# A change to a kernel

A Trainium2 kernel in raw Bass. Each change is traced through the code before it is run; then its result is given, and at the end why.

## The inputs

From the reference program:

~~~python
kernel_name = 'mk_conv_seq_d4_conv_nhwc512_r4_6b8c22'
~~~

The reference program's inputs, by name, type and shape:

~~~text
x: float32 [8, 16, 16, 128]
L0_conv_gn_gamma: float32 [128]
L0_conv_gn_beta: float32 [128]
L0_conv_wq: float32 [128, 128]
L0_conv_bq: float32 [128]
L0_conv_wk: float32 [128, 128]
L0_conv_bk: float32 [128]
L0_conv_wv: float32 [128, 128]
L0_conv_bv: float32 [128]
L1_conv_Wq: float32 [128, 16]
L1_conv_bq: float32 [16]
L1_conv_Wk: float32 [128, 16]
L1_conv_bk: float32 [16]
L1_conv_Wv: float32 [128, 128]
L1_conv_bv: float32 [128]
L1_conv_gamma: float32 [1]
L2_conv_Wb: float32 [128, 16]
L2_conv_Wc: float32 [128, 16]
L2_conv_Wd: float32 [128, 128]
L2_conv_gamma: float32 [1]
L3_conv_w_q: float32 [128, 128]
L3_conv_b_q: float32 [128]
L3_conv_w_k: float32 [128, 128]
L3_conv_b_k: float32 [128]
L3_conv_w_v: float32 [128, 128]
L3_conv_b_v: float32 [128]
L3_conv_w_o: float32 [128, 128]
L3_conv_b_o: float32 [128]
~~~

## The kernel

This version passes the check below. Parts that the changes do not touch are left out, as marked.

~~~python
import numpy as np
import concourse.bass as bass
from concourse import mybir
from contextlib import ExitStack
IMAGES, SIDE, C = 8, 16, 128
TOK = SIDE * SIDE
TILES = TOK // 128
GROUPS = 16
GN_EPS = 1e-3
DQK = C // 8
HEADS, DH = 8, 16
PSIDE = SIDE // 2
PTOK = PSIDE * PSIDE
HKEY = PTOK // HEADS
KEYS = HKEY * HEADS
STRIPS, STRIP = 4, 32
HALVES = HEADS // STRIPS
HTOK = TOK // HEADS
PAIRS = HEADS // 2
BANKS = 8
BLK_ROWS = 128 // SIDE
HALF = IMAGES // 2
BIG = float(2 ** 100)
PARTS = 3
def constants():
    n = np.full(PSIDE, 3.0)
    n[-1] = 2.0
    f = {"ident": np.eye(128), "group_avg": np.kron(np.eye(GROUPS), np.full((C // GROUPS,) * 2, GROUPS / C)),
         "inv_count": np.broadcast_to((1.0 / np.outer(n, n)).reshape(1, PTOK), (128, PTOK))}
    left, right = np.zeros((128, 128)), np.zeros((128, 128))
    rows = np.kron(np.eye(BLK_ROWS), np.ones((1, SIDE)))
    left[:BLK_ROWS], left[BLK_ROWS] = rows, 1.0
    right[:BLK_ROWS], right[BLK_ROWS] = rows * BIG, -BIG
    chunk = np.zeros((128, HEADS * 2 * PTOK))
    for part in range(PARTS):
        chunk[STRIP * part:STRIP * part + HEADS] = np.kron(np.eye(HEADS), np.ones((1, 2 * PTOK)))
    b = {"mask_left": left, "mask_right": right, "chunk_of": chunk}
    return {k: v.astype(np.float32) for k, v in f.items()}, {k: v.astype(np.float32) for k, v in b.items()}
def arrange(i):
    def column(v):
        out = np.zeros((128, 1), np.float32)
        out[:v.shape[0], 0] = v
        return out
    def everywhere(v):
        return np.broadcast_to(v.reshape(1, -1), (128, v.size))
    def strips(w):
        out = np.zeros((w.shape[0], HEADS, STRIP), np.float32)
        out[:, :, 0:DH] = w.reshape(-1, HEADS, DH)
        return out.reshape(w.shape[0], HALVES * 128)
    def pair(k, v):
        both = np.stack([k.reshape(-1, HEADS, DH), v.reshape(-1, HEADS, DH)], axis=2)
        return np.repeat(both[:, :, None], STRIPS, axis=2)
# ... lines 53 to 57 left out
    bkv3 = np.zeros((128, 128), np.float32)
    for part in range(PARTS):
        bkv3[STRIP * part:STRIP * part + HEADS] = pair(i["L3_conv_b_k"], i["L3_conv_b_v"]).reshape(HEADS, 128)
    return [
        {"w0q": i["L0_conv_wq"], "w0k": i["L0_conv_wk"], "w0v": i["L0_conv_wv"],
         "gn_gamma": column(i["L0_conv_gn_gamma"]), "gn_beta": column(i["L0_conv_gn_beta"]),
         "bq0": column(i["L0_conv_bq"]), "bk0": column(i["L0_conv_bk"]), "bv0": column(i["L0_conv_bv"]),
         "bq1": column(i["L1_conv_bq"]), "bk1": column(i["L1_conv_bk"]), "bv1": column(i["L1_conv_bv"]),
         "gamma1": everywhere(i["L1_conv_gamma"]), "gamma2": everywhere(i["L2_conv_gamma"]), "bq3": bq3.T},
        {"w1qk": qk1, "w1v": i["L1_conv_Wv"], "w2qk_turned": turned2, "w2v": i["L2_conv_Wd"]},
        {"w3q": strips(i["L3_conv_w_q"]), "w3o": i["L3_conv_w_o"], "bo3": everywhere(i["L3_conv_b_o"]), "bkv3": bkv3,
         "w3kv": pair(i["L3_conv_w_k"], i["L3_conv_w_v"]).reshape(128, HEADS * 128)},
    ]
def build(nc, x, packs, out):
    f32, bf16 = mybir.dt.float32, mybir.dt.bfloat16
    ALU, ACT, AX = mybir.AluOpType, mybir.ActivationFunctionType, mybir.AxisListType
    x_v = x.rearrange("b (t a) w c -> (a w) b t c", t=TILES)
    out_v = out.rearrange("b (t a) w c -> b (a w) t c", t=TILES)
    ctx = ExitStack()
    with ctx:
        def sb(name, shape, dt=f32):
            return ctx.enter_context(nc.sbuf_tensor(name, shape, dt))
        def sem(name):
            return ctx.enter_context(nc.semaphore(name))
        CONST_F, CONST_B, W0, W12, W3 = range(5)
        packed = [sb(f"packed{n}", [128, ap.shape[1]], bf16 if n == CONST_B else f32) for n, (ap, _) in enumerate(packs)]
        part = {name: packed[n][:, a:b] for n, (_, where) in enumerate(packs) for name, (a, b) in where.items()}
        ident, group_avg, inv_count = part["ident"], part["group_avg"], part["inv_count"]
        mask_l, mask_r = part["mask_left"][0:BLK_ROWS + 1, :], part["mask_right"][0:BLK_ROWS + 1, :]
        chunk_of = part["chunk_of"][0:STRIP * PARTS, :]
        bkv3 = part["bkv3"][0:STRIP * PARTS, :]
# ... lines 89 to 91 left out
        x_in = [x_all[:, g] for g in range(IMAGES)]
        xT = [sb(f"xT{g}", [128, TOK]) for g in range(IMAGES)]
        qT = [sb(f"qT{g}", [128, 2, TOK]) for g in range(IMAGES)]
# ... lines 95 to 100 left out
        stats = sb("stats", [128, IMAGES, 2, 3])
        means = sb("means", [128, IMAGES])
        spread = sb("spread", [128, IMAGES, 2])
        scale_gn, shift_gn = sb("scale_gn", [128, IMAGES]), sb("shift_gn", [128, IMAGES])
        var_gn, neg_half = sb("var_gn", [128, IMAGES]), sb("neg_half", [128, HALF])
        warm = sb("warm", [128, 1])
        poolT = [sb(f"poolT{i}", [128, 2, PSIDE, PSIDE]) for i in range(IMAGES // 2)]
        kdiag = [sb(f"kdiag{i}", [128, STRIPS, 2 * HEADS * KEYS]) for i in range(IMAGES // 2)]
        vdiag = [sb(f"vdiag{i}", [128, 2 * HEADS, 2, DH + 1]) for i in range(IMAGES // 2)]
        q2v = [probT[g][:, 1, :] for g in range(IMAGES)]
        poolW = [prob[g][:, 0, 0:SIDE * PSIDE].rearrange("p (h w) -> p h w", w=PSIDE) for g in range(IMAGES)]
        o_tok, oT, y = v, [qT[g][:, 0, :] for g in range(IMAGES)], x_in
        bank = [ctx.enter_context(nc.psum_tensor(f"bank{b}", [128, 512], f32)) for b in range(BANKS)]
        steps = [("norm", 0, 0), ("qk", 0, 4), ("v", 0, 4), ("scores", 0, 4), ("scale", 0, 3), ("probT", 0, 3), ("o", 0, 3)]
        for layer in (1, 2):
            steps += [("qkv", layer, 3), ("scores", layer, 3), ("scale", layer, 2), ("probT", layer, 3), ("o", layer, 2)]
        steps += [("pool", 3, 0), ("kv", 3, 3), ("q", 3, 1), ("vd", 3, 2), ("scores3", 3, 1), ("probT3", 3, 4), ("pv", 3, 3),
                  ("oT", 3, 3), ("y", 3, 2)]
        due, start = [], 0
        for n, (kind, layer, distance) in enumerate(steps):
            start += distance
            for g in range(IMAGES):
                if kind not in ("kv", "vd"):
                    due.append((start + g, -n, kind, layer, g))
                elif g % 2:
                    due.append((start + g, -n, kind, layer, g - 1))
        sequence = [task[2:] for task in sorted(due)]
        sequence.insert(sequence.index(("qkv", 1, 0)), ("setup", 1, 0))
        sequence.insert(sequence.index(("scores", 2, 0)), ("setup", 2, 0))
        order = [("xT", 0, 0), ("xT", 0, 2)]
        order += [("group mean", 0, 0), ("xT", 0, 4), ("group var", 0, 0), ("xT", 0, 6)]
        order += [("group mean", 0, HALF), ("group var", 0, HALF), ("w2g", 2, 0)]
        parts_of = {"kv": ("kv0", "kv1"), "scores3": ("scores0", "scores1"), "probT3": ("probT0", "probT1"),
                    "norm": (), "scale": (), "pool": (), "setup": ()}
        for step, layer, g in sequence:
            order += [(kind, layer, g) for kind in parts_of.get(step, (step,))]
        place = {tile: n for n, tile in enumerate(order)}
        filled = [sem(f"filled{b}") for b in range(BANKS)]
        drained = [sem(f"drained{b}") for b in range(BANKS)]
        def psum(kind, layer, g=0):
            return bank[place[kind, layer, g] % BANKS]
        def filled_by(kind, layer, g=0):
            return filled[place[kind, layer, g] % BANKS], 1
        def drained_by(kind, layer, g=0):
            return drained[place[kind, layer, g] % BANKS], 1
        def count(kind, layer, g=0):
            return place[kind, layer, g] // BANKS + 1
        def wait_filled(eng, kind, layer, g=0):
            eng.wait_ge(filled[place[kind, layer, g] % BANKS], count(kind, layer, g))
        def wait_drained(eng, kind, layer, g=0):
            eng.wait_ge(drained[place[kind, layer, g] % BANKS], count(kind, layer, g))
        def view(ap, n):
            return ap.rearrange("p (n f) -> p n f", n=n)
        s_packed = [sem(f"packed_loaded{n}") for n in range(len(packs))]
        s_x = [sem(f"x_loaded{g}") for g in range(IMAGES)]
        s_y = sem("y_stored")
        s_half, s_zero, s_ones, s_bkv = sem("half_set"), sem("zeros_set"), sem("ones_set"), sem("kv_bias_step")
        s_gated, s_bias = sem("gates_applied"), sem("biases_scaled")
        s_norm, s_moments, s_rstd, s_factors, s_normed = (sem(n) for n in (
            "norm_step", "channel_moments", "inverse_deviations", "norm_factors", "x_normed"))
        s_qk1 = sem("qk1_ready")
        s_max, s_inv, s_scaled0, s_scaled1 = (sem(n) for n in ("max_ready", "inv_ready", "prob0_scaled", "prob1_scaled"))
        s_pool = sem("pool_step")
        s_strips, s_max3, s_exp3, s_inv3 = sem("kdiag_strips"), sem("max3_ready"), sem("exp3_ready"), sem("inv3_ready")
        def nth(step, layer, g):
            return [(s, l, n) for s, l, n in sequence if s == step].index((step, layer, g)) + 1
        def keys_of(layer):
            return 128 if layer == 1 else TOK
        def kv_strip(g, k, b):
            at, half = slice(STRIP * b, STRIP * b + STRIP), HEADS // 2
            to = kdiag[g // 2][at, b, :].rearrange("p (j c m) -> p c j m", c=HEADS, m=HKEY)[:, half * k:half * k + half, :, :]
            return to, psum(f"kv{k}", 3, g)[at, :].rearrange("p (c j m) -> p c j m", c=half, m=HKEY)
        POOL_STEPS = 5
        KV_BIAS_STEPS = 1 + PARTS * (PARTS - 1)
        DVE_STRIPS = 2
        EARLY, LATE = 2, 2
        block = ctx.enter_context(nc.Block())
        def clear_kdiag(eng, g):
            at = slice(g % 2 * HEADS * KEYS, (g % 2 + 1) * HEADS * KEYS)
            eng.memset(kdiag[g // 2][:, :, at], 0.0).then_inc(s_zero, 1)
        @block.sync
        def _(sp):
            for g in range(0, IMAGES, 4):
                sp.dma_start(x_all[:, g:g + 2], x_v[:, g:g + 2]).then_inc(s_x[g], 16)
            sp.dma_start(packed[W12][:, :], packs[W12][0]).then_inc(s_packed[W12], 16)
            sp.dma_start(packed[CONST_B][:, :], packs[CONST_B][0]).then_inc(s_packed[CONST_B], 16)
            for g in range(IMAGES):
                wait_drained(sp, "y", 3, g)
                sp.dma_start(out_v[g], y[g][:, :, :]).then_inc(s_y, 16)
            sp.wait_ge(s_y, 16 * IMAGES)
        @block.gpsimd
        def _(pool):
            nc.gpsimd.memset(neg_half[:, :], -0.5).then_inc(s_half, 1)
            pool.wait_ge(s_half, 1)
            for g in range(EARLY, IMAGES - LATE):
                clear_kdiag(nc.gpsimd, g)
            for n in range(2):
                wait_drained(pool, "group var", 0, n * HALF)
                at = slice(n * HALF, (n + 1) * HALF)
                nc.gpsimd.tensor_tensor(var_gn[:, at], var_gn[:, at], neg_half[:, :], ALU.pow).then_inc(s_rstd, 1)
            pool.wait_ge(s_packed[W12], 16)
            pool.wait_ge(s_packed[W0], 16)
            for w, gate in (("w1v", "gamma1"), ("w2v", "gamma2")):
                nc.gpsimd.tensor_scalar(part[w], part[w], part[gate], None, ALU.mult).then_inc(s_gated, 1)
            for step, layer, g in sequence:
                if step == "scale":
                    pool.wait_ge(s_inv, nth("scale", layer, g))
                    p = prob[g][:, 1, 0:keys_of(layer)]
                    nc.gpsimd.tensor_tensor(p, p, inv[g][:, 1, 0:1].broadcast_to([128, keys_of(layer)]), ALU.mult)\
                        .then_inc(s_scaled1, 1)
                if step == "setup" and layer == 1:
                    for late in range(IMAGES - LATE, IMAGES):
                        clear_kdiag(nc.gpsimd, late)
                    for i in range(IMAGES // 2):
                        nc.gpsimd.memset(vdiag[i][:, :, :, :], 0.0).then_inc(s_zero, 1)
                if step == "pool":
                    wait_drained(pool, "o", 2, g)
                    xi = xT[g][:, :].rearrange("p (h w) -> p h w", w=SIDE)
                    w, p = poolW[g], poolT[g // 2][:, g % 2, :, :]
                    first = g * POOL_STEPS
                    nc.gpsimd.tensor_tensor(w[:, :, :], xi[:, :, 0::2], xi[:, :, 1::2], ALU.add).then_inc(s_pool, 1)
                    pool.wait_ge(s_pool, first + 1)
                    nc.gpsimd.tensor_tensor(w[:, :, 0:PSIDE - 1], w[:, :, 0:PSIDE - 1], xi[:, :, 2::2], ALU.add)\
                        .then_inc(s_pool, 1)
                    pool.wait_ge(s_pool, first + 2)
                    nc.gpsimd.tensor_tensor(p, w[:, 0::2, :], w[:, 1::2, :], ALU.add).then_inc(s_pool, 1)
                    pool.wait_ge(s_pool, first + 3)
                    nc.gpsimd.tensor_tensor(p[:, 0:PSIDE - 1, :], p[:, 0:PSIDE - 1, :], w[:, 2::2, :], ALU.add).then_inc(s_pool, 1)
                    pool.wait_ge(s_pool, first + 4)
                    nc.gpsimd.tensor_tensor(p, p, view(inv_count, PSIDE), ALU.mult).then_inc(s_pool, 1)
        @block.scalar
        def _(act):
            act.dma_start(packed[CONST_F][:, :], packs[CONST_F][0]).then_inc(s_packed[CONST_F], 16)
            for g in range(2, IMAGES, 4):
                act.dma_start(x_all[:, g:g + 2], x_v[:, g:g + 2]).then_inc(s_x[g], 16)
            act.dma_start(packed[W0][:, :], packs[W0][0]).then_inc(s_packed[W0], 16)
            act.dma_start(packed[W3][:, :], packs[W3][0]).then_inc(s_packed[W3], 16)
            def normalise(g):
                wait_filled(act, "xT", 0, g - g % 2)
                act.wait_ge(s_factors, g // HALF + 1)
                last = nc.scalar.activation(xT[g][:, :], view(psum("xT", 0, g - g % 2)[:, :], 2)[:, g % 2, :], ACT.Identity,
                                            bias=shift_gn[:, g:g + 1], scale=scale_gn[:, g:g + 1])
                last.then_inc(*(drained_by("xT", 0, g - 1) if g % 2 else (s_normed, 1)))
            def values(layer, g):
                kind = "v" if layer == 0 else "qkv"
                wait_filled(act, kind, layer, g)
                ps = psum(kind, layer, g)
                if layer == 0:
                    last = nc.scalar.activation(v[g][:, :, :], view(ps[:, 0:TOK], TILES), ACT.Copy)
                elif layer == 1:
                    act.wait_ge(s_qk1, g + 1)
                    last = nc.scalar.activation(v[g][:, :, :], view(ps[:, TOK:], TILES), ACT.Copy)
                else:
                    last = nc.scalar.activation(q2v[g], ps[:, :], ACT.Copy)
                last.then_inc(*drained_by(kind, layer, g))
            def exponentials(layer, g):
                keys = keys_of(layer)
                act.wait_ge(s_max, nth("scores", layer, g))
                for t in range(TILES):
                    last = nc.scalar.activation(prob[g][:, t, 0:keys], psum("scores", layer, g)[:, keys * t:keys * t + keys],
                                                ACT.Exp, bias=negmax[g][:, t, 0:1], accum_out=total[g][:, t:t + 1])
                last.then_inc(*drained_by("scores", layer, g))
            def kv_strips(g):
                for k in range(2):
                    wait_filled(act, f"kv{k}", 3, g)
                    for b in range(DVE_STRIPS, STRIPS):
                        if b == STRIPS - 1:
                            act.wait_ge(s_strips, g + k + 1)
                        last = nc.scalar.activation(*kv_strip(g, k, b), ACT.Copy)
                    last.then_inc(*drained_by(f"kv{k}", 3, g))
            def queries3(g):
                wait_filled(act, "q", 3, g)
                for a in range(HALVES):
                    last = nc.scalar.activation(qT[g][:, a, :], psum("q", 3, g)[:, TOK * a:TOK * a + TOK], ACT.Identity,
                                                bias=part["bq3"][:, a:a + 1], scale=float(DH) ** -0.5)
                last.then_inc(*drained_by("q", 3, g))
            def values3(g):
                wait_filled(act, "vd", 3, g)
                ps = psum("vd", 3, g)[:, 0:2 * PAIRS * STRIP].rearrange("p (i e) -> p i e", e=STRIP)
                vd = vdiag[g // 2][:, :, :, :].rearrange("p (i two) c e -> p i two c e", two=2)
                for c2 in range(2):
                    for odd in range(2):
                        last = nc.scalar.activation(vd[KEYS * c2:KEYS * c2 + KEYS, :, odd, c2, 0:DH],
                                                    ps[KEYS * odd:KEYS * odd + KEYS, :, DH:], ACT.Copy)
                last.then_inc(*drained_by("vd", 3, g))
            act.wait_ge(s_packed[CONST_F], 16)
            nc.scalar.activation(warm[:, :], ident[:, 0:1], ACT.Exp)
            for step, layer, g in sequence:
# ... lines 289 to 294 left out
                if step == "probT":
                    wait_filled(act, "probT", layer, g)
                    keys = TILES * keys_of(layer)
                    nc.scalar.activation(probT[g][:, 0, 0:keys], psum("probT", layer, g)[:, 0:keys], ACT.Copy)\
                        .then_inc(*drained_by("probT", layer, g))
                if step == "kv":
                    if g == 0:
                        act.wait_ge(s_zero, IMAGES + IMAGES // 2)
                    kv_strips(g)
                if step == "q":
                    if g == 0:
                        act.wait_ge(s_bias, 2)
                    queries3(g)
                if step == "vd":
                    values3(g)
                if step == "scores3":
                    for t in range(TILES):
                        wait_drained(act, f"scores{t}", 3, g)
                        nc.scalar.activation(prob[g][:, t, :], prob[g][:, t, :], ACT.Exp).then_inc(s_exp3, 1)
                if step == "probT3":
                    for t in range(TILES):
                        wait_filled(act, f"probT{t}", 3, g)
                        nc.scalar.activation(probT[g][:, t, :], psum(f"probT{t}", 3, g)[:, :], ACT.Copy)\
                            .then_inc(*drained_by(f"probT{t}", 3, g))
                if step == "oT":
                    wait_filled(act, "oT", 3, g)
                    nc.scalar.activation(oT[g], psum("oT", 3, g)[:, 0:TOK], ACT.Copy).then_inc(*drained_by("oT", 3, g))
        @block.vector
        def _(dve):
            steps = [0]
            def link(ins):
                ins.then_inc(s_norm, 1)
                steps[0] += 1
                dve.wait_ge(s_norm, steps[0])
            def moments(g):
                wait_filled(dve, "xT", 0, g - g % 2)
                nc.vector.bn_stats(stats[:, g, :, :], view(psum("xT", 0, g - g % 2)[:, :], 2)[:, g % 2, :]).then_inc(s_moments, 1)
            def deviations(g):
                at = slice(g, g + HALF)
                wait_filled(dve, "group mean", 0, g)
                link(nc.vector.tensor_scalar(means[:, at], psum("group mean", 0, g)[:, 0:HALF], 0.5, None, ALU.mult))
                link(nc.vector.tensor_tensor(spread[:, at, :], stats[:, at, :, 1],
                                             means[:, at].unsqueeze(2).broadcast_to([128, HALF, 2]), ALU.subtract))
                link(nc.vector.tensor_tensor(spread[:, at, :], spread[:, at, :], spread[:, at, :], ALU.mult))
                nc.vector.scalar_tensor_tensor(out=spread[:, at, :], in0=stats[:, at, :, 2], scalar=2.0 / TOK, in1=spread[:, at, :],
                                               op0=ALU.mult, op1=ALU.add).then_inc(*drained_by("group mean", 0, g))
            def variances(g):
                at = slice(g, g + HALF)
                wait_filled(dve, "group var", 0, g)
                nc.vector.tensor_scalar(var_gn[:, at], psum("group var", 0, g)[:, 0:HALF], 0.5, GN_EPS, ALU.mult, ALU.add)\
                    .then_inc(*drained_by("group var", 0, g))
            def factors(g):
                at = slice(g, g + HALF)
                dve.wait_ge(s_packed[W0], 16)
                dve.wait_ge(s_rstd, g // HALF + 1)
                link(nc.vector.tensor_scalar(scale_gn[:, at], var_gn[:, at], part["gn_gamma"], None, ALU.mult))
                link(nc.vector.tensor_tensor(means[:, at], means[:, at], scale_gn[:, at], ALU.mult))
                nc.vector.tensor_scalar(shift_gn[:, at], means[:, at], -1.0, part["gn_beta"], ALU.mult, ALU.add).then_inc(s_factors, 1)
            def prepare():
                nc.vector.tensor_scalar(part["bv1"], part["bv1"], part["gamma1"], None, ALU.mult).then_inc(s_bias, 1)
                nc.vector.tensor_scalar(part["bq3"], part["bq3"], float(DH) ** -0.5, None, ALU.mult).then_inc(s_bias, 1)
                dve.wait_ge(s_packed[W3], 16)
                nc.vector.tensor_copy(bkv3_parts[:, :], bkv3).then_inc(s_bkv, 1)
                done = 1
                for k in range(1, PARTS):
                    for at in (slice(STRIP * p, STRIP * p + STRIP) for p in range(k, PARTS)):
                        dve.wait_ge(s_bkv, done)
                        nc.vector.tensor_tensor(bkv3[at], bkv3[at], bkv3_parts[at, :], ALU.subtract).then_inc(s_bkv, 1)
                        dve.wait_ge(s_bkv, done + 1)
                        nc.vector.tensor_copy(bkv3_parts[at, :], bkv3[at]).then_inc(s_bkv, 1)
                        done += 2
                assert done == KV_BIAS_STEPS
                dve.wait_ge(s_bias, 2)
            def ones():
                dve.wait_ge(s_zero, IMAGES + IMAGES // 2)
                for i in range(IMAGES // 2):
                    for c2 in range(2):
                        nc.vector.memset(vdiag[i][KEYS * c2:KEYS * c2 + KEYS, :, c2, DH:DH + 1], 1.0).then_inc(s_ones, 1)
            def queries_keys(layer, g):
                if layer == 0:
                    wait_filled(dve, "qk", 0, g)
                    ps = psum("qk", 0, g)
                    nc.vector.tensor_scalar(qT[g][:, 0, :], ps[:, 0:TOK], part["bq0"], float(C) ** -0.5, ALU.add, ALU.mult)
                    nc.vector.tensor_scalar(qT[g][:, 1, :], ps[:, TOK:], part["bk0"], None, ALU.add).then_inc(*drained_by("qk", 0, g))
                if layer == 1:
                    wait_filled(dve, "qkv", 1, g)
                    ps = psum("qkv", 1, g)
                    nc.vector.tensor_scalar(qT[g][0:DQK, 0, :], ps[0:DQK, 0:TOK], part["bq1"][0:DQK], 0.0, ALU.add, ALU.max)
                    nc.vector.tensor_scalar(qT[g][0:DQK, 1, :], ps[STRIP:STRIP + DQK, 0:TOK], part["bk1"][0:DQK], 0.0,
                                            ALU.add, ALU.max).then_inc(s_qk1, 1)
            def maxima(layer, g):
                wait_filled(dve, "scores", layer, g)
                nc.vector.tensor_reduce(out=negmax[g][:, :, 0], in_=view(psum("scores", layer, g)[:, 0:TILES * keys_of(layer)], TILES),
                                        op=ALU.max, axis=AX.X, negate=True).then_inc(s_max, 1)
            def scale_prob(layer, g):
                wait_drained(dve, "scores", layer, g)
                nc.vector.reciprocal(inv[g][:, :, 0], total[g][:, :]).then_inc(s_inv, 1)
                dve.wait_ge(s_inv, nth("scale", layer, g))
                p = prob[g][:, 0, 0:keys_of(layer)]
                nc.vector.tensor_scalar(p, p, inv[g][:, 0, 0:1], None, ALU.mult).then_inc(s_scaled0, 1)
            def update(layer, g):
                wait_filled(dve, "o", layer, g)
                ps = psum("o", layer, g)[:, 0:TOK]
                if layer < 2:
                    last = nc.vector.scalar_tensor_tensor(out=xT[g][:, :], in0=ps, scalar=part[("bv0", "bv1")[layer]],
                                                          in1=xT[g][:, :], op0=ALU.add, op1=ALU.add)
                else:
                    last = nc.vector.tensor_tensor(xT[g][:, :], ps, xT[g][:, :], ALU.add)
                last.then_inc(*drained_by("o", layer, g))
            def scores3(g, t):
                wait_filled(dve, f"scores{t}", 3, g)
                s3 = view(psum(f"scores{t}", 3, g)[:, :], HEADS)
                nc.vector.tensor_reduce(out=negmax[g][:, t, :], in_=s3, op=ALU.max, axis=AX.X, negate=True).then_inc(s_max3, 1)
                dve.wait_ge(s_max3, TILES * g + t + 1)
                nc.vector.tensor_tensor(view(prob[g][:, t, :], HEADS), s3,
                                        negmax[g][:, t, :].unsqueeze(2).broadcast_to([128, HEADS, KEYS]), ALU.add)\
                    .then_inc(*drained_by(f"scores{t}", 3, g))
            def outputs3(g):
                wait_filled(dve, "pv", 3, g)
                pv = psum("pv", 3, g)[:, 0:TILES * HEADS * (DH + 1)].rearrange("p (c e) -> p c e", e=DH + 1)
                inv3 = inv[g][:, :, :].rearrange("p t c -> p (t c)")
                nc.vector.reciprocal(inv3, pv[:, :, DH]).then_inc(s_inv3, 1)
                dve.wait_ge(s_inv3, g + 1)
                nc.vector.tensor_tensor(o_tok[g][:, :, :].rearrange("p t (c d) -> p (t c) d", d=DH), pv[:, :, 0:DH],
                                        inv3.unsqueeze(2).broadcast_to([128, TILES * HEADS, DH]), ALU.mult)\
                    .then_inc(*drained_by("pv", 3, g))
# ... lines 421 to 433 left out
            factors(HALF)
            wait_filled(dve, "w2g", 2)
            nc.vector.tensor_copy(w2g[:, :], psum("w2g", 2)[:, 0:C]).then_inc(*drained_by("w2g", 2))
            for step, layer, g in sequence:
                if step in ("qk", "qkv"):
# ... lines 439 to 447 left out
                if step == "kv":
                    for k in range(2):
                        wait_filled(dve, f"kv{k}", 3, g)
                        for b in range(DVE_STRIPS):
                            last = nc.vector.tensor_copy(*kv_strip(g, k, b))
                        last.then_inc(s_strips, 1)
                if step == "scores3":
                    for t in range(TILES):
                        scores3(g, t)
                if step == "pv":
                    outputs3(g)
                if step == "y":
                    wait_filled(dve, "y", 3, g)
                    nc.vector.tensor_tensor(y[g][:, :, :], view(psum("y", 3, g)[:, 0:TOK], TILES),
                                            part["bo3"].unsqueeze(1).broadcast_to([128, TILES, C]), ALU.add)\
                        .then_inc(*drained_by("y", 3, g))
        @block.tensor
        def _(pe):
            mm, transpose = nc.tensor.matmul, nc.tensor.transpose
            def begin(kind, layer, g=0):
                b, n = place[kind, layer, g] % BANKS, count(kind, layer, g)
                if n > 1:
                    pe.wait_ge(drained[b], n - 1)
                return bank[b]
            def averages(kind, g, of):
                ps = begin(kind, 0, g)
                for half in range(2):
                    last = mm(ps[:, 0:HALF], group_avg, of[:, :, half], start=half == 0, stop=half == 1)
                last.then_inc(*filled_by(kind, 0, g))
            def project(layer, g):
                if layer == 0 and g % 2 == 0:
                    pe.wait_ge(s_normed, g // 2 + 1)
                elif layer == 0:
                    wait_drained(pe, "xT", 0, g - 1)
                else:
                    wait_drained(pe, "o", layer - 1, g)
                kind = ("qk", "qkv", "qkv")[layer]
                ps = begin(kind, layer, g)
                if layer == 0:
                    mm(ps[:, 0:TOK], part["w0q"], xT[g][:, :], start=True, stop=True)
                    mm(ps[:, TOK:], part["w0k"], xT[g][:, :], start=True, stop=True).then_inc(*filled_by(kind, layer, g))
                    return
                w, width = ((part["w1qk"], 2 * STRIP), (w2g[:, :], C))[layer - 1]
                mm(ps[0:width, 0:TOK], w, xT[g][:, :], start=True, stop=True)
                for t in range(TILES):
                    last = mm(ps[:, TOK + C * t:TOK + C * t + C], xT[g][:, 128 * t:128 * t + 128], part[("w1v", "w2v")[layer - 1]],
                              start=True, stop=True)
                last.then_inc(*filled_by(kind, layer, g))
            def values0(g):
                ps = begin("v", 0, g)
                for t in range(TILES):
                    last = mm(ps[:, C * t:C * t + C], xT[g][:, 128 * t:128 * t + 128], part["w0v"], start=True, stop=True)
                last.then_inc(*filled_by("v", 0, g))
            def score(layer, g):
                if layer == 1:
# ... lines 503 to 516 left out
            def turn_prob(layer, g):
                ps = begin("probT", layer, g)
                for t, scaled in enumerate((s_scaled0, s_scaled1)):
                    pe.wait_ge(scaled, nth("scale", layer, g))
                    for k in range(keys_of(layer) // 128):
                        last = transpose(ps[:, TOK * k + 128 * t:TOK * k + 128 * t + 128], prob[g][:, t, 128 * k:128 * k + 128], ident)
                last.then_inc(*filled_by("probT", layer, g))
            def apply(layer, g):
                wait_drained(pe, ("v", "qkv", "qkv")[layer], layer, g)
                wait_drained(pe, "probT", layer, g)
                vals = q2v[g][:, TOK:].rearrange("p (t c) -> p t c", c=C) if layer == 2 else v[g][:, :, :]
                ps = begin("o", layer, g)
                for k in range(TILES):
                    if layer == 1:
                        last = mm(ps[:, 128 * k:128 * k + 128], vals[:, k, :], probT[g][:, 0, 128 * k:128 * k + 128],
                                  start=True, stop=True)
                    else:
                        last = mm(ps[:, 0:TOK], vals[:, k, :], probT[g][:, 0, TOK * k:TOK * k + TOK], start=k == 0, stop=k == TILES - 1)
                last.then_inc(*filled_by("o", layer, g))
            def keys_values3(g):
                pe.wait_ge(s_pool, (g + 2) * POOL_STEPS)
                half = HEADS // 2
                for k in range(2):
                    ps = begin(f"kv{k}", 3, g)
                    mm(ps[:, :], bkv3_parts[:, :], chunk_of[:, 512 * k:512 * k + 512], start=True, stop=False, skip_group_check=True)
                    for c in range(half * k, half * k + half):
                        at = 128 * (c % half)
                        last = mm(ps[:, at:at + 2 * PTOK], part["w3kv"][:, 128 * c:128 * c + 128],
                                  poolT[g // 2][:, :, :, :].rearrange("p i h w -> p (i h w)"), start=False, stop=c % half == half - 1,
                                  skip_group_check=True)
                    last.then_inc(*filled_by(f"kv{k}", 3, g))
            def queries3(g):
                ps = begin("q", 3, g)
                for a in range(HALVES):
                    last = mm(ps[:, TOK * a:TOK * a + TOK], part["w3q"][:, 128 * a:128 * a + 128], xT[g][:, :], start=True, stop=True)
                last.then_inc(*filled_by("q", 3, g))
            def turn_values3(g):
                wait_drained(pe, "kv0", 3, g)
                wait_drained(pe, "kv1", 3, g)
                ps = begin("vd", 3, g)
                for i in range(2 * PAIRS):
                    last = transpose(ps[:, STRIP * i:STRIP * i + STRIP], kdiag[g // 2][0:STRIP, 0, 128 * i:128 * i + 128],
                                     ident[0:STRIP, 0:STRIP])
                last.then_inc(*filled_by("vd", 3, g))
            def score3(g, t):
                wait_drained(pe, "q", 3, g)
                ps = begin(f"scores{t}", 3, g)
                for a in range(HALVES):
                    for s in range(STRIPS):
                        j = STRIPS * t + s
                        key = KEYS * (HEADS * (g % 2) + j)
                        last = mm(view(ps[STRIP * s:STRIP * s + STRIP, TOK * a:TOK * a + TOK], STRIPS),
                                  qT[g][:, a, HTOK * j:HTOK * j + HTOK], kdiag[g // 2][:, :, key:key + KEYS], start=True, stop=True)
                last.then_inc(*filled_by(f"scores{t}", 3, g))
            def turn_prob3(g, t):
                pe.wait_ge(s_exp3, TILES * g + t + 1)
                ps = begin(f"probT{t}", 3, g)
                for p in range(PAIRS):
                    last = transpose(ps[:, 128 * p:128 * p + 128], prob[g][:, t, 128 * p:128 * p + 128], ident)
                last.then_inc(*filled_by(f"probT{t}", 3, g))
            def apply3(g):
                wait_drained(pe, "vd", 3, g - g % 2)
                ps = begin("pv", 3, g)
                for t in range(TILES):
                    wait_drained(pe, f"probT{t}", 3, g)
                    for p in range(PAIRS):
                        for s in range(STRIPS):
                            at = (t * PAIRS + p) * 2 * (DH + 1)
                            last = mm(ps[STRIP * s:STRIP * s + STRIP, at:at + 2 * (DH + 1)],
                                      probT[g][:, t, 128 * p + STRIP * s:128 * p + STRIP * s + STRIP],
                                      vdiag[g // 2][:, HEADS * (g % 2) + STRIPS * t + s, :, :].rearrange("p c e -> p (c e)"),
                                      start=True, stop=True)
                last.then_inc(*filled_by("pv", 3, g))
            def turn_output3(g):
                wait_drained(pe, "pv", 3, g)
                ps = begin("oT", 3, g)
                for t in range(TILES):
                    last = transpose(ps[:, 128 * t:128 * t + 128], o_tok[g][:, t, :], ident)
                last.then_inc(*filled_by("oT", 3, g))
            def out3(g):
                wait_drained(pe, "oT", 3, g)
                ps = begin("y", 3, g)
                for t in range(TILES):
                    mm(ps[:, C * t:C * t + C], oT[g][:, 128 * t:128 * t + 128], part["w3o"], start=True, stop=False)
                    last = mm(ps[:, C * t:C * t + C], xT[g][:, 128 * t:128 * t + 128], ident, start=False, stop=True)
                last.then_inc(*filled_by("y", 3, g))
            def turn_images(g):
                pe.wait_ge(s_x[g], 16)
                ps = begin("xT", 0, g)
                for n in range(2 * TILES):
                    last = transpose(ps[:, 128 * n:128 * n + 128], x_in[g + n // TILES][:, n % TILES, :], ident)
                last.then_inc(*filled_by("xT", 0, g))
            def group_means(g):
                pe.wait_ge(s_moments, g + HALF)
                averages("group mean", g, stats[:, g:g + HALF, :, 1])
            def group_variances(g):
                wait_drained(pe, "group mean", 0, g)
                averages("group var", g, spread[:, g:g + HALF, :])
            pe.wait_ge(s_packed[CONST_F], 16)
            turn_images(0)
            turn_images(2)
            group_means(0)
            turn_images(4)
            group_variances(0)
            turn_images(6)
            group_means(HALF)
            group_variances(HALF)
            pe.wait_ge(s_packed[W12], 16)
            turned = part["w2qk_turned"][0:DQK, :]
            mm(begin("w2g", 2)[:, 0:C], turned[:, 0:C], turned[:, C:], start=True, stop=True).then_inc(*filled_by("w2g", 2))
            pe.wait_ge(s_packed[W0], 16)
            for step, layer, g in sequence:
                if step in ("qk", "qkv"):
                    if step == "qkv" and g == 0:
# ... lines 631 to 635 left out
                if step == "scores":
                    if layer == 1 and g == 0:
                        pe.wait_ge(s_packed[CONST_B], 16)
                    score(layer, g)
                if step == "probT":
# ... lines 641 to 643 left out
                if step == "kv":
                    if g == 0:
                        pe.wait_ge(s_packed[W3], 16)
                        pe.wait_ge(s_bkv, KV_BIAS_STEPS)
                    keys_values3(g)
# ... lines 649 to 653 left out
                    for t in range(TILES):
                        score3(g, t)
                if step == "probT3":
                    for t in range(TILES):
                        turn_prob3(g, t)
                if step == "pv":
                    if g == 0:
                        pe.wait_ge(s_ones, IMAGES)
                    apply3(g)
                if step == "oT":
                    turn_output3(g)
                if step == "y":
                    out3(g)
def kernel(**inputs):
    import numpy as _np
    import ml_dtypes as _mld
    import concourse.bacc as _bacc
    from concourse import mybir as _mybir
    from concourse.bass_utils import run_bass_kernel_spmd as _run
# ... lines 673 to 677 left out
    for n, group in enumerate(groups):
        where, at = {}, 0
# ... lines 680 to 686 left out
        packs.append((nc.dram_tensor(f"in_pack{n}_dram", a.shape, _mybir.dt.from_np(a.dtype), kind="ExternalInput").ap(), where))
    x = nc.dram_tensor("in_x_dram", inputs["x"].shape, _mybir.dt.float32, kind="ExternalInput").ap()
    out = nc.dram_tensor("out_0_dram", (IMAGES, SIDE, SIDE, C), _mybir.dt.float32, kind="ExternalOutput").ap()
# ... lines 690 to 693 left out
~~~

## The check

Each version is built for the chip and then run in the instruction-level simulator with its race detector on. The run must end, and the outputs must be finite and agree with the reference within bounds. A version can fail by a data race, a semaphore race, a deadlock, NaN or inf, wrong values, a read of memory that it has not written, or a refusal by the build. The simulator fills memory that was never written with NaN and refuses most reads of bytes that still belong to an earlier tile.

## Change 1, to the kernel above

~~~diff
--- before.py
+++ after.py
@@ -25,7 +25,7 @@
 def constants():
     n = np.full(PSIDE, 3.0)
     n[-1] = 2.0
-    f = {"ident": np.eye(128), "group_avg": np.kron(np.eye(GROUPS), np.full((C // GROUPS,) * 2, GROUPS / C)),
+    f = {"ident": np.eye(128), "group_avg": np.kron(np.eye(GROUPS), np.full((C // GROUPS,) * 2, 0.5 * GROUPS / C)),
          "inv_count": np.broadcast_to((1.0 / np.outer(n, n)).reshape(1, PTOK), (128, PTOK))}
     left, right = np.zeros((128, 128)), np.zeros((128, 128))
     rows = np.kron(np.eye(BLK_ROWS), np.ones((1, SIDE)))
@@ -65,7 +65,7 @@
          "bq1": column(i["L1_conv_bq"]), "bk1": column(i["L1_conv_bk"]), "bv1": column(i["L1_conv_bv"]),
          "gamma1": everywhere(i["L1_conv_gamma"]), "gamma2": everywhere(i["L2_conv_gamma"]), "bq3": bq3.T},
         {"w1qk": qk1, "w1v": i["L1_conv_Wv"], "w2qk_turned": turned2, "w2v": i["L2_conv_Wd"]},
-        {"w3q": strips(i["L3_conv_w_q"]), "w3o": i["L3_conv_w_o"], "bo3": everywhere(i["L3_conv_b_o"]), "bkv3": bkv3,
+        {"w3q": strips(i["L3_conv_w_q"]), "w3o": i["L3_conv_w_o"], "bo3": column(i["L3_conv_b_o"]), "bkv3": bkv3,
          "w3kv": pair(i["L3_conv_w_k"], i["L3_conv_w_v"]).reshape(128, HEADS * 128)},
     ]
 def build(nc, x, packs, out):
@@ -109,13 +109,13 @@
         vdiag = [sb(f"vdiag{i}", [128, 2 * HEADS, 2, DH + 1]) for i in range(IMAGES // 2)]
         q2v = [probT[g][:, 1, :] for g in range(IMAGES)]
         poolW = [prob[g][:, 0, 0:SIDE * PSIDE].rearrange("p (h w) -> p h w", w=PSIDE) for g in range(IMAGES)]
-        o_tok, oT, y = v, [qT[g][:, 0, :] for g in range(IMAGES)], x_in
+        o_tok, oT, y, xb = v, [qT[g][:, 0, :] for g in range(IMAGES)], x_in, [qT[g][:, 1, :] for g in range(IMAGES)]
         bank = [ctx.enter_context(nc.psum_tensor(f"bank{b}", [128, 512], f32)) for b in range(BANKS)]
         steps = [("norm", 0, 0), ("qk", 0, 4), ("v", 0, 4), ("scores", 0, 4), ("scale", 0, 3), ("probT", 0, 3), ("o", 0, 3)]
         for layer in (1, 2):
             steps += [("qkv", layer, 3), ("scores", layer, 3), ("scale", layer, 2), ("probT", layer, 3), ("o", layer, 2)]
-        steps += [("pool", 3, 0), ("kv", 3, 3), ("q", 3, 1), ("vd", 3, 2), ("scores3", 3, 1), ("probT3", 3, 4), ("pv", 3, 3),
-                  ("oT", 3, 3), ("y", 3, 2)]
+        steps += [("pool", 3, 0), ("kv", 3, 3), ("q", 3, 1), ("vd", 3, 2), ("scores3", 3, 1), ("probT3", 3, 4), ("xb", 3, 0), ("pv", 3, 3),
+                  ("x", 3, 1), ("oT", 3, 2), ("y", 3, 2)]
         due, start = [], 0
         for n, (kind, layer, distance) in enumerate(steps):
             start += distance
@@ -128,10 +128,10 @@
         sequence.insert(sequence.index(("qkv", 1, 0)), ("setup", 1, 0))
         sequence.insert(sequence.index(("scores", 2, 0)), ("setup", 2, 0))
         order = [("xT", 0, 0), ("xT", 0, 2)]
-        order += [("group mean", 0, 0), ("xT", 0, 4), ("group var", 0, 0), ("xT", 0, 6)]
+        order += [("xT", 0, 4), ("group mean", 0, 0), ("xT", 0, 6), ("group var", 0, 0)]
         order += [("group mean", 0, HALF), ("group var", 0, HALF), ("w2g", 2, 0)]
         parts_of = {"kv": ("kv0", "kv1"), "scores3": ("scores0", "scores1"), "probT3": ("probT0", "probT1"),
-                    "norm": (), "scale": (), "pool": (), "setup": ()}
+                    "norm": (), "scale": (), "pool": (), "setup": (), "xb": ()}
         for step, layer, g in sequence:
             order += [(kind, layer, g) for kind in parts_of.get(step, (step,))]
         place = {tile: n for n, tile in enumerate(order)}
@@ -160,7 +160,7 @@
             "norm_step", "channel_moments", "inverse_deviations", "norm_factors", "x_normed"))
         s_qk1 = sem("qk1_ready")
         s_max, s_inv, s_scaled0, s_scaled1 = (sem(n) for n in ("max_ready", "inv_ready", "prob0_scaled", "prob1_scaled"))
-        s_pool = sem("pool_step")
+        s_pool, s_xb = sem("pool_step"), sem("output_bias_added")
         s_strips, s_max3, s_exp3, s_inv3 = sem("kdiag_strips"), sem("max3_ready"), sem("exp3_ready"), sem("inv3_ready")
         def nth(step, layer, g):
             return [(s, l, n) for s, l, n in sequence if s == step].index((step, layer, g)) + 1
@@ -213,6 +213,9 @@
                         clear_kdiag(nc.gpsimd, late)
                     for i in range(IMAGES // 2):
                         nc.gpsimd.memset(vdiag[i][:, :, :, :], 0.0).then_inc(s_zero, 1)
+                if step == "xb":
+                    wait_filled(pool, "scores1", 3, g)
+                    nc.gpsimd.tensor_scalar(xb[g], xT[g][:, :], part["bo3"], None, ALU.add).then_inc(s_xb, 1)
                 if step == "pool":
                     wait_drained(pool, "o", 2, g)
                     xi = xT[g][:, :].rearrange("p (h w) -> p h w", w=SIDE)
@@ -237,7 +240,7 @@
             act.dma_start(packed[W3][:, :], packs[W3][0]).then_inc(s_packed[W3], 16)
             def normalise(g):
                 wait_filled(act, "xT", 0, g - g % 2)
-                act.wait_ge(s_factors, g // HALF + 1)
+                act.wait_ge(s_factors, 2 * (g // HALF + 1))
                 last = nc.scalar.activation(xT[g][:, :], view(psum("xT", 0, g - g % 2)[:, :], 2)[:, g % 2, :], ACT.Identity,
                                             bias=shift_gn[:, g:g + 1], scale=scale_gn[:, g:g + 1])
                 last.then_inc(*(drained_by("xT", 0, g - 1) if g % 2 else (s_normed, 1)))
@@ -316,6 +319,9 @@
                         wait_filled(act, f"probT{t}", 3, g)
                         nc.scalar.activation(probT[g][:, t, :], psum(f"probT{t}", 3, g)[:, :], ACT.Copy)\
                             .then_inc(*drained_by(f"probT{t}", 3, g))
+                if step == "x":
+                    wait_filled(act, "x", 3, g)
+                    nc.scalar.activation(y[g], view(psum("x", 3, g)[:, 0:TOK], TILES), ACT.Copy).then_inc(*drained_by("x", 3, g))
                 if step == "oT":
                     wait_filled(act, "oT", 3, g)
                     nc.scalar.activation(oT[g], psum("oT", 3, g)[:, 0:TOK], ACT.Copy).then_inc(*drained_by("oT", 3, g))
@@ -331,25 +337,28 @@
                 nc.vector.bn_stats(stats[:, g, :, :], view(psum("xT", 0, g - g % 2)[:, :], 2)[:, g % 2, :]).then_inc(s_moments, 1)
             def deviations(g):
                 at = slice(g, g + HALF)
+                dve.wait_ge(s_moments, g + HALF)
+                link(nc.vector.tensor_scalar(stats[:, at, :, 2], stats[:, at, :, 2], 2.0 / TOK, GN_EPS, ALU.mult, ALU.add))
                 wait_filled(dve, "group mean", 0, g)
-                link(nc.vector.tensor_scalar(means[:, at], psum("group mean", 0, g)[:, 0:HALF], 0.5, None, ALU.mult))
+                link(nc.vector.tensor_reduce(out=means[:, at], in_=psum("group mean", 0, g)[:, 0:2 * HALF].rearrange(
+                    "p (g h) -> p g h", h=2), op=ALU.add, axis=AX.X))
                 link(nc.vector.tensor_tensor(spread[:, at, :], stats[:, at, :, 1],
                                              means[:, at].unsqueeze(2).broadcast_to([128, HALF, 2]), ALU.subtract))
                 link(nc.vector.tensor_tensor(spread[:, at, :], spread[:, at, :], spread[:, at, :], ALU.mult))
-                nc.vector.scalar_tensor_tensor(out=spread[:, at, :], in0=stats[:, at, :, 2], scalar=2.0 / TOK, in1=spread[:, at, :],
-                                               op0=ALU.mult, op1=ALU.add).then_inc(*drained_by("group mean", 0, g))
+                nc.vector.tensor_tensor(spread[:, at, :], spread[:, at, :], stats[:, at, :, 2], ALU.add).then_inc(*drained_by("group mean", 0, g))
             def variances(g):
                 at = slice(g, g + HALF)
                 wait_filled(dve, "group var", 0, g)
-                nc.vector.tensor_scalar(var_gn[:, at], psum("group var", 0, g)[:, 0:HALF], 0.5, GN_EPS, ALU.mult, ALU.add)\
-                    .then_inc(*drained_by("group var", 0, g))
+                nc.vector.tensor_reduce(out=var_gn[:, at], in_=psum("group var", 0, g)[:, 0:2 * HALF].rearrange("p (g h) -> p g h", h=2),
+                                        op=ALU.add, axis=AX.X).then_inc(*drained_by("group var", 0, g))
+                dve.wait_ge(s_packed[W0], 16)
+                link(nc.vector.tensor_scalar(means[:, at], means[:, at], -1.0, part["gn_gamma"], ALU.mult, ALU.mult))
             def factors(g):
                 at = slice(g, g + HALF)
-                dve.wait_ge(s_packed[W0], 16)
                 dve.wait_ge(s_rstd, g // HALF + 1)
-                link(nc.vector.tensor_scalar(scale_gn[:, at], var_gn[:, at], part["gn_gamma"], None, ALU.mult))
-                link(nc.vector.tensor_tensor(means[:, at], means[:, at], scale_gn[:, at], ALU.mult))
-                nc.vector.tensor_scalar(shift_gn[:, at], means[:, at], -1.0, part["gn_beta"], ALU.mult, ALU.add).then_inc(s_factors, 1)
+                nc.vector.tensor_scalar(scale_gn[:, at], var_gn[:, at], part["gn_gamma"], None, ALU.mult).then_inc(s_factors, 1)
+                link(nc.vector.tensor_tensor(shift_gn[:, at], means[:, at], var_gn[:, at], ALU.mult))
+                nc.vector.tensor_scalar(shift_gn[:, at], shift_gn[:, at], part["gn_beta"], None, ALU.add).then_inc(s_factors, 1)
             def prepare():
                 nc.vector.tensor_scalar(part["bv1"], part["bv1"], part["gamma1"], None, ALU.mult).then_inc(s_bias, 1)
                 nc.vector.tensor_scalar(part["bq3"], part["bq3"], float(DH) ** -0.5, None, ALU.mult).then_inc(s_bias, 1)
@@ -458,8 +467,8 @@
                     outputs3(g)
                 if step == "y":
                     wait_filled(dve, "y", 3, g)
-                    nc.vector.tensor_tensor(y[g][:, :, :], view(psum("y", 3, g)[:, 0:TOK], TILES),
-                                            part["bo3"].unsqueeze(1).broadcast_to([128, TILES, C]), ALU.add)\
+                    wait_drained(dve, "x", 3, g)
+                    nc.vector.tensor_tensor(y[g], view(psum("y", 3, g)[:, 0:TOK], TILES), y[g], ALU.add)\
                         .then_inc(*drained_by("y", 3, g))
         @block.tensor
         def _(pe):
@@ -470,10 +479,7 @@
                     pe.wait_ge(drained[b], n - 1)
                 return bank[b]
             def averages(kind, g, of):
-                ps = begin(kind, 0, g)
-                for half in range(2):
-                    last = mm(ps[:, 0:HALF], group_avg, of[:, :, half], start=half == 0, stop=half == 1)
-                last.then_inc(*filled_by(kind, 0, g))
+                mm(begin(kind, 0, g)[:, 0:2 * HALF], group_avg, of, start=True, stop=True).then_inc(*filled_by(kind, 0, g))
             def project(layer, g):
                 if layer == 0 and g % 2 == 0:
                     pe.wait_ge(s_normed, g // 2 + 1)
@@ -593,12 +599,17 @@
                 for t in range(TILES):
                     last = transpose(ps[:, 128 * t:128 * t + 128], o_tok[g][:, t, :], ident)
                 last.then_inc(*filled_by("oT", 3, g))
+            def turn_back(g):
+                pe.wait_ge(s_xb, g + 1)
+                ps = begin("x", 3, g)
+                for t in range(TILES):
+                    last = transpose(ps[:, C * t:C * t + C], xb[g][:, 128 * t:128 * t + 128], ident)
+                last.then_inc(*filled_by("x", 3, g))
             def out3(g):
                 wait_drained(pe, "oT", 3, g)
                 ps = begin("y", 3, g)
                 for t in range(TILES):
-                    mm(ps[:, C * t:C * t + C], oT[g][:, 128 * t:128 * t + 128], part["w3o"], start=True, stop=False)
-                    last = mm(ps[:, C * t:C * t + C], xT[g][:, 128 * t:128 * t + 128], ident, start=False, stop=True)
+                    last = mm(ps[:, C * t:C * t + C], oT[g][:, 128 * t:128 * t + 128], part["w3o"], start=True, stop=True)
                 last.then_inc(*filled_by("y", 3, g))
             def turn_images(g):
                 pe.wait_ge(s_x[g], 16)
@@ -615,10 +626,10 @@
             pe.wait_ge(s_packed[CONST_F], 16)
             turn_images(0)
             turn_images(2)
+            turn_images(4)
             group_means(0)
-            turn_images(4)
+            turn_images(6)
             group_variances(0)
-            turn_images(6)
             group_means(HALF)
             group_variances(HALF)
             pe.wait_ge(s_packed[W12], 16)
@@ -660,6 +671,8 @@
                     if g == 0:
                         pe.wait_ge(s_ones, IMAGES)
                     apply3(g)
+                if step == "x":
+                    turn_back(g)
                 if step == "oT":
                     turn_output3(g)
                 if step == "y":
~~~

### Trace

1. The hunks, in order.
   - `group_avg` entries are halved.
   - `bo3` becomes one column.
   - `xb` names `qT[g][:, 1, :]`.
   - Steps `xb` and `x` are added, and the `oT` distance becomes 2.
   - The prologue order moves `xT` 4 and 6 earlier, in `order` and on PE alike.
   - `s_xb` is added.
   - Pool gains the `xb` addition.
   - ACT waits for twice as many `s_factors`, and copies tile `x` into `y[g]`.
   - DVE changes `deviations`, `variances`, `factors` and the `y` addition.
   - PE uses one matmul in `averages`, gains `turn_back`, and `out3` loses its identity matmul.

2. Halved constant: is the mean still right? A row of `group_avg` holds eight entries of 0.5 * 16 / 128 = 1/16, summing to 1/2. The matmul leaves eight columns, two halves for each of four images, and the `tensor_reduce` over `h` adds the two. That gives (m0 + m1)/2 averaged over the group, which equals the old result with its 0.5. The variance has the same weight. The epsilon is added to each half's variance, so it comes out as 2 * 1/2 * `GN_EPS`. The arithmetic agrees.

3. `averages` shapes. `of` is `stats[:, g:g + HALF, :, 1]`, i.e. [128, 4, 2] with element steps 6 and 3, against `ps[:, 0:8]`. The element counts agree and the order is (g, h), as the reduce reads it. Partitions come from dim 0 alone. Does the builder insist on equal ranks? The printed code always gives matmul equal ranks, so no line settles it, and the Trainium skill does not say. It stays a small doubt; the operand itself is an expressible strided pattern. The reduces have one PSUM input each.

4. In-place `stats[:, at, :, 2]`. DVE waits `s_moments` at 4 for g = 0 and 8 for g = 4, so its own `bn_stats` writes have landed. PE reads index 1 of the same records, perhaps at the same moment. Index 1 and index 2 are different 4-byte words, so no byte is shared; only a detector working on bounding ranges would object. The last addition reads index 2 after `link` has waited `s_norm`. `means`, both steps of `spread` and this rescale are each linked. The final `spread` write carries `drained_by("group mean", 0, g)`, which `group_variances` awaits before reading it. No conflict on any byte.

5. `variances` and `factors`. `means` becomes -mean * gamma after its earlier reader was linked, and W0 is awaited just before for `gn_gamma`. Does that wait block a cycle? The W0 load is issued on ACT before its compute loop and depends on nothing, so no. Pool raises `var_gn` to -0.5 after the reduce's drained increment. DVE awaits `s_rstd`, then forms scale = rstd * gamma and shift = -mean * gamma * rstd + beta, with a `link` between the two shift operations. `gn_beta` is also in W0. The formula matches the removed one.

6. `s_factors`. Each call to `factors` now increments twice, from one engine. Images 0 to 3 wait for 2; images 4 to 7 wait for 4. Could 2 be reached with the shift of the first half unwritten? That would need an increment of the second call, which follows on the same DVE queue; the Trainium skill gives DVE as strict FIFO. `factors(HALF)` also waits `s_rstd` at 2. Both first-half increments are thus behind the value 2.

7. Prologue banks. The places are now xT0:0, xT2:1, xT4:2, mean0:3, xT6:4, var0:5, mean4:6, var4:7, w2g:8 (bank 0). PE's calls have that order. `group_means(0)` waits `s_moments` at 4, which needs only xT0 and xT2. Lines 421 to 433, which order DVE here, are left out. PE now supplies image tiles earlier than before, and `turn_images(4)` and `turn_images(6)` have only load waits, so the move adds no dependence on DVE.

8. Reuse of those banks. w2g needs xT0 drained by `normalise(1)`. `qk` 0 is place 9, bank 1, freed by `normalise(3)`. `qk` 1 is bank 2, now freed by `normalise(5)`; `qk` 3 is bank 4, freed by `normalise(7)`. Can these ring? `norm` 5 and 7 follow `qk` 1 and 3 in the sequence, but they run on ACT, whose printed work before them is only earlier norms. They need `factors(HALF)`, which DVE runs before its loop and before the w2g wait. PE has issued all of its statistics by then. The loop does not close.

9. Layer 3 schedule. Counted from `pool` at S: kv S+3, q S+4, vd S+6, scores3 S+7, probT3 and xb S+11, pv S+14, x S+15, oT S+17, y S+19. For one g, x comes before oT and y, and oT and y keep their times. All `pool` steps end by S+7, before xb 0 at S+11 on the Pool queue. xb 0, 3 and 7 each await `scores1` of the same image, filled at S+7+g. PE's x awaits xb four slots later. Apart from Pool's wait for `o` of layer 2 in its `pool` step, every wait here points backwards in the common sequence, so the longer bank rotation does not deadlock.

10. `xb` bytes. `qT[g][:, 1, :]` was written by `queries3` and read by both `scores3` parts. `wait_filled(pool, "scores1", 3, g)` is the increment on the last matmul; the Trainium skill says that matmuls complete in program order, so part 0 is done too. ACT's later `oT` writes index 0 only. `xT[g]` was last written by the layer 2 update, which Pool awaited in its `pool` step. The operands are all SBUF.

11. `bo3` on Pool: who waits for W3? Pool itself does not. PE awaits `s_packed[W3]` at 16 in `kv`, g = 0, before any `scores1`, so the filled wait carries that order. The column has one fp32 per partition, and partitions of `xT` are channels, so the bias lands on the right axis. `tensor_scalar` takes it as a pointer scalar.

12. `turn_back`. `s_xb` reaches g + 1 after Pool completes g + 1 additions. One core may run ahead, but an increment needs all eight cores, so the count is safe. Each 128-column block of [channel, token] becomes [token, channel] at columns `C * t`. `ident` is fp32 like its data.

13. `y` memory. `y[g]` is `x_in[g]`, last read by PE in `turn_images`; ACT writes it after a later PE increment. Shapes are [128, 2, 128] on both sides. DVE waits both `y` filled and `x` drained, then adds the PSUM tile and `y[g]` in place. The store waits `y` drained. Tiles x and y either occupy different banks or are separated by `begin`.

14. `out3` now has `start=True, stop=True` per block. The second start clears bits over the bank, but the first block no longer accumulates, so its data stays. Residual and bias arrive through `y[g]` exactly once.

15. Forecast. No fault followed from the printed lines. What remains is the rank of the `averages` operand, the interleaved `stats` words, and the hidden DVE prologue. The riskiest new access is Pool overwriting `qT[g][:, 1, :]`, closed by `wait_filled(pool, "scores1", 3, g)`. The version is expected to pass.

Verdict before the run: it passes the check (chance of passing: 83 in 100).

### Result

The version passed the check.

## Why change 1 passed

A near version failed with a data race:

~~~text
RaceCondition: Single-core race (core 0)
READ(stats) without proper synchronization with prior op WRITE(stats) which is DVE instruction #3, but this READ is only synchronized with DVE instructions through #0.
Prior Instruction I-627 : DVE BNStats wait:S[filled0]>=1 out=[dt.float32@stats_set:[[48, 128], [1, 6]]] in=[dt.float32@bank0_set:[[512, 128], [1, 256]]]  update:S[channel_moments]++1
[cut]
~~~

From that version to this one:

~~~diff
--- before.py
+++ after.py
@@ -338,4 +338,5 @@
             def deviations(g):
                 at = slice(g, g + HALF)
+                dve.wait_ge(s_moments, g + HALF)
                 link(nc.vector.tensor_scalar(stats[:, at, :, 2], stats[:, at, :, 2], 2.0 / TOK, GN_EPS, ALU.mult, ALU.add))
                 wait_filled(dve, "group mean", 0, g)
~~~

The easiest place to break was the new rescale in `deviations`. It reads and overwrites `stats[:, at, :, 2]`, which `bn_stats` wrote on the same engine. In the kernel before the change, the first access to `stats` there came after `wait_filled(dve, "group mean", 0, g)`. PE fills that tile only after `pe.wait_ge(s_moments, g + HALF)`, so the wait carried the order. The rescale now stands ahead of it and needs its own: `dve.wait_ge(s_moments, g + HALF)`, which is 4 for images 0 to 3 and 8 for 4 to 7.

The near version lacks only that line. Its message names a DVE `BNStats` (I-627, DVE instruction #3) writing `stats`, and a READ synchronized with DVE only through #0. The reader is cut; likely it is the rescale. I-627 takes `bank0`, so it serves image 0 or 1.

The rule comes from the message, and the Trainium skill agrees: a same-engine read after a write on VectorE needs a semaphore wait or an explicit drain, since the automatic pipeline drain does not make the data visible. The skill measured stale reads for consecutive operations and says that one intervening VectorE operation removed them, so harm on a chip from I-627's own pair is not shown (not run).

After the rescale, `link` orders it before the addition that reads index 2.

The trace in hindsight. The forecast was right. Step 4 decided it: it tied the rescale to `s_moments` at 4 and 8 and to `link`. One step is false: step 8 says ACT's printed work before norms 5 and 7 "is only earlier norms", but ACT also starts its loads, waits for `s_packed[CONST_F]` and runs the `warm` Exp; none of these waits for DVE, so the conclusion stands.

The run settles, for build and simulator, the operand rank in step 3, the interleaved `stats` words in step 4 and the semaphore count in step 6. Steps 7 and 8 rested partly on left-out lines: the DVE prologue and part of ACT's loop.

To carry over. When a change places a VectorE operation ahead of a wait that used to cover its inputs, check that it has its own semaphore wait on the earlier VectorE writes, or an explicit drain: program order on that engine does not replace it.
